# A change to a kernel

A Trainium2 kernel in raw Bass. Each change is traced through the code before it is run; then its result is given, and at the end why.

## The inputs

The reference program's inputs, by name, type and shape:

~~~text
x: float32 [64, 64, 512]
cond_1024: float32 [64, 256]
L0_cond_W3: float32 [256, 512]
L0_cond_b3: float32 [512]
L0_cond_W2: float32 [512, 512]
L0_cond_b2: float32 [512]
L0_ffn_W_base: float32 [512, 512]
L0_ffn_b_base: float32 [512]
L0_ffn_A_s: float32 [512, 16]
L0_ffn_B_s: float32 [16, 512]
L0_ffn_A_r: float32 [6, 512, 16]
L0_ffn_B_r: float32 [6, 16, 512]
L0_ffn_W_router: float32 [512, 6]
L0_ffn_b_router: float32 [6]
~~~

## The kernel

This version passes the check below. Parts that the changes do not touch are left out, as marked.

~~~python
import concourse.bass as bass
from concourse import mybir
from contextlib import ExitStack
def adaln_ffn(nc, x, cond, W3, b3, W2, b2, W_base, b_base, A_s, B_s, A_r, B_r, W_router, b_router, out):
    F32 = mybir.dt.float32
    F32R = mybir.dt.float32r
    ALU = mybir.AluOpType
    ACT = mybir.ActivationFunctionType
    AX = mybir.AxisListType
    P = 128
    B, N, D = x.shape
    Q = cond.shape[1]
    E, _, R = A_r.shape
    KC = D // P
    QC = Q // P
    TG = 512
    TT = TG // P
    BG = TG // N
    NG = B * N // TG
    S = 32
    NQ = P // S
    ONE = E
    SH = 16
    RO = 32
    WARM_LOAD, WARM_W3 = 9, 4
    assert ONE < SH and SH + R <= RO and RO + E * R == P and TT == KC and NG % 2 == 0 and NG >= 4
    x_groups = x.rearrange("b n d -> (b n) d").rearrange("(g t p) d -> g p t d", t=TT, p=P)
    x_quarters = x.rearrange("b n d -> (b n) d").rearrange("(g b i) (q f) -> g q i b f", b=TG // S, i=S, q=NQ)
    out_groups = out.rearrange("b n d -> (b n) d").rearrange("(g t p) d -> g p t d", t=TT, p=P)
    ctx = ExitStack()
    with ctx:
        def sb(name, shape, dt=F32):
            return ctx.enter_context(nc.sbuf_tensor(name, shape, dt))
        def bank(name):
            return ctx.enter_context(nc.psum_tensor(name, [P, 512], F32))
        def sem(name):
            return ctx.enter_context(nc.semaphore(name))
        edge = sb("edge", [P, 480])
        x_nat = [sb(f"x_nat{i}", [P, TT, D]) for i in range(2)]
        x_quart = [sb(f"x_quart{i}", [P, TG // S, KC * S]) for i in range(2)]
        xT = [sb(f"xT{i}", [P, TG]) for i in range(2)]
        out_nat = [sb(f"out_nat{i}", [P, TT, D]) for i in range(2)]
        x1_sum = sb("x1_sum", [P, KC, TG])
        x1_full = sb("x1_full", [P, KC, TG])
        x1_hi = [sb(f"x1_hi{i}", [P, KC, TG], F32R) for i in range(2)]
        x1_lo = [sb(f"x1_lo{i}", [P, KC, TG], F32R) for i in range(2)]
        y_hi = sb("y_hi", [P, KC, TG], F32R)
        y_lo = sb("y_lo", [P, KC, TG], F32R)
        h_sb = sb("h_sb", [P, TG])
        hw_full = sb("hw_full", [P, TG])
        hw_hi = sb("hw_hi", [P, TG], F32R)
        hw_lo = sb("hw_lo", [P, TG], F32R)
        W2_f = sb("W2_f", [P, KC, D])
        Wb_f = sb("Wb_f", [P, KC, D])
        Wd_f = sb("Wd_f", [P, KC, P])
        Wu_f = sb("Wu_f", [P, D])
        W2_hi = sb("W2_hi", [P, KC, D], F32R)
        W2_lo = sb("W2_lo", [P, KC, D], F32R)
        Wb_hi = sb("Wb_hi", [P, KC, D], F32R)
        Wb_lo = sb("Wb_lo", [P, KC, D], F32R)
# ... lines 61 to 68 left out
        vsum_head = sb("vsum_head", [P, KC, BG])
# ... lines 70 to 73 left out
        W3_sb = sb("W3_sb", [P, QC, D])
        cond_sb = sb("cond_sb", [B, Q])
        condT = sb("condT", [P, QC, B])
        qT = sb("qT", [P, KC, B])
        b3_sb = sb("b3_sb", [P, KC])
        b2_sb = sb("b2_sb", [P, KC])
        h_bias = sb("h_bias", [P, 1])
        ident = sb("ident", [P, P])
        earlier = sb("earlier", [P, E, E])
# ... lines 83 to 91 left out
        rden = sb("rden", [P, TT])
        w_full = sb("w_full", [P, TT, E])
        w_nat = sb("w_nat", [P, TT, S])
        w_pack = sb("w_pack", [P, TT, S], F32R)
        wT = sb("wT", [P, P])
        pick_one = sb("pick_one", [S, P])
        m2_ps = [bank(f"m2_ps{t}") for t in range(TT)]
        m1_ps = [bank(f"m1_ps{m}") for m in range(KC - 1)] + [m2_ps[2]]
        hT = bank("hT")
        q_ps = m1_ps
        head_ps = [m2_ps[0], m2_ps[1], m2_ps[3], hT]
        x_loaded = [sem(f"x_loaded{i}") for i in range(2)]
        head_loaded = [sem(f"head_loaded{t}") for t in range(TT)]
        head_turned = sem("head_turned")
        quart_loaded = [sem(f"quart_loaded{i}") for i in range(2)]
        stored = [sem(f"stored{i}") for i in range(2)]
        cond_loaded, W3_loaded, b3_loaded, b2_loaded = sem("cond_loaded"), sem("W3_loaded"), sem("b3_loaded"), sem("b2_loaded")
        W2_loaded = [sem(f"W2_loaded{c}") for c in range(KC)]
        Wb_loaded, Wd_loaded, Wu_loaded = sem("Wb_loaded"), sem("Wd_loaded"), sem("Wu_loaded")
        bias_loaded = sem("bias_loaded")
        idle_ready = sem("idle_ready")
        zeroed, ident_ready, const_ready = sem("zeroed"), sem("ident_ready"), sem("const_ready")
        bias_ready = sem("bias_ready")
        condT_done, condT_copied, q_done, qT_ready = sem("condT_done"), sem("condT_copied"), sem("q_done"), sem("qT_ready")
        W2_hi_ready, Wb_hi_ready, Wd_hi_ready, Wu_hi_ready = sem("W2_hi_ready"), sem("Wb_hi_ready"), sem("Wd_hi_ready"), sem("Wu_hi_ready")
        W2_lo_ready, Wb_lo_ready, Wd_lo_ready, Wu_lo_ready = sem("W2_lo_ready"), sem("Wb_lo_ready"), sem("Wd_lo_ready"), sem("Wu_lo_ready")
        vsum_head_ready = sem("vsum_head_ready")
        xT_ready, vsum_ready, x1_sum_ready, x1_full_ready = sem("xT_ready"), sem("vsum_ready"), sem("x1_sum_ready"), sem("x1_full_ready")
        x1_hi_ready, x1_lo_ready = sem("x1_hi_ready"), sem("x1_lo_ready")
        m1_done, y_full_ready, y_hi_ready, y_lo_ready = sem("m1_done"), sem("y_full_ready"), sem("y_hi_ready"), sem("y_lo_ready")
        h_done, h_ready = sem("h_done"), sem("h_ready")
# ... lines 123 to 128 left out
        GATE_STEPS = 9
        UP_TILES = (2, 0, 1, 3)
        block = ctx.enter_context(nc.Block())
        def per_batch(ap):
            return ap.rearrange("p (b n) -> p b n", n=N)
        def nth(g, par, unit):
            return (g + par) * (unit // 2)
        def turned(g, c):
            return KC * (g - 1) + c + 1
        def steps(eng, step):
            for g in range(3):
                step(g, g % 2)
            with eng.Fori(0, (NG - 4) // 2) as pair:
                for half in range(2):
                    step(pair * 2 + (3 + half), (3 + half) % 2)
            step(NG - 1, (NG - 1) % 2)
        def place(g):
            return tuple(isinstance(g, int) and g == n for n in (0, 1, NG - 1))
        def load_A_r(eng, chunks):
            for k in chunks:
                eng.dma_start(Wd_f[:, k, RO:P].rearrange("p (e r) -> p e r", r=R),
                              A_r[:, k * P:(k + 1) * P, :].rearrange("e p r -> p e r")).then_inc(Wd_loaded, 16)
        @block.sync
        def _(sp):
            def at(groups, g):
                if isinstance(g, int):
                    return groups[g]
                view = groups[bass.ds(g, 1)]
                return view.rearrange("a p t d -> (a p) t d") if len(view.shape) == 4 else \
                    view.rearrange("a q p t d -> (a q) p t d")
            def load_quarters(g, par):
                quarters = at(x_quarters, g)
                for q in range(NQ):
                    sp.dma_start(x_quart[par][q * S:(q + 1) * S, :, :], quarters[q]).then_inc(quart_loaded[par], 16)
            for t in range(TT):
                sp.dma_start(x_nat[0][:, t, :], x_groups[0][:, t, :]).then_inc(head_loaded[t], 16)
            sp.dma_start(W3_sb[:, :, :], W3.rearrange("(k p) d -> p k d", p=P)).then_inc(W3_loaded, 16)
            for c in range(KC):
                sp.dma_start(W2_f[:, c, :], W2.rearrange("(p c) n -> p c n", c=KC)[:, c, :]).then_inc(W2_loaded[c], 16)
            sp.dma_start(Wb_f[:, :, :], W_base.rearrange("(k p) d -> p k d", p=P)).then_inc(Wb_loaded, 16)
            sp.wait_ge(zeroed, 3)
            sp.dma_start(Wd_f[:, :, 0:E], W_router.rearrange("(k p) e -> p k e", p=P)).then_inc(Wd_loaded, 16)
            sp.dma_start(Wd_f[:, :, SH:SH + R], A_s.rearrange("(k p) r -> p k r", p=P)).then_inc(Wd_loaded, 16)
            load_A_r(sp, range(KC // 2, KC))
            load_quarters(1, 1)
            sp.dma_start(b2_sb[:, :], b2.rearrange("(k p) -> p k", p=P), allow_slow_non_contiguous=True).then_inc(b2_loaded, 16)
            sp.wait_ge(zeroed, 4)
            sp.dma_start(Wu_f[ONE:ONE + 1, :], b_base.rearrange("(a d) -> a d", a=1)).then_inc(Wu_loaded, 16)
            sp.dma_start(Wu_f[SH:SH + R, :], B_s).then_inc(Wu_loaded, 16)
            sp.dma_start(Wu_f[RO:P, :], B_r.rearrange("e r d -> (e r) d")).then_inc(Wu_loaded, 16)
            def store(g, par, added=(2, 3, 3, 4)):
                for t in range(TT):
                    sp.wait_ge(out_ready, TT * g + added[t])
                    sp.dma_start(at(out_groups, g)[:, t, :], out_nat[par][:, t, :]).then_inc(stored[par], 16)
            def step(g, par, first=False):
                if not (isinstance(g, int) and g + 2 >= NG):
                    if not first:
                        sp.wait_ge(xT_ready, turned(g, KC - 1))
                    load_quarters(g + 2, par)
                if not first:
                    store(g - 1, 1 - par)
                if not (isinstance(g, int) and g + 1 >= NG):
                    sp.dma_start(x_nat[1 - par][:, :, :], at(x_groups, g + 1)).then_inc(x_loaded[1 - par], 16)
                    sp.wait_ge(wT_ready, g + 1)
                    for q in range(NQ):
                        spread = wT[q * S:q * S + E, :].unsqueeze(1).to_broadcast([E, R, P])
                        sp.dma_start(gatesT[RO:P, q * P:(q + 1) * P], spread).then_inc(gates_spread, 16)
            step(0, 0, first=True)
            with sp.Fori(0, (NG - 4) // 2) as pair:
                for half in range(2):
                    step(pair * 2 + (1 + half), (1 + half) % 2)
            for g in range(NG - 3, NG):
                step(g, g % 2)
            store(NG - 1, (NG - 1) % 2, (1, 2, 3, 4))
            for par in range(2):
                sp.wait_ge(stored[par], 16 * TT * (NG // 2))
        @block.gpsimd
        def _(pool):
            nc.gpsimd.memset(ident[:, :], 0.0).then_inc(zeroed, 1)
            nc.gpsimd.memset(earlier[:, :, :], 1.0).then_inc(zeroed, 1)
            nc.gpsimd.memset(Wd_f[:, :, :], 0.0).then_inc(zeroed, 1)
            nc.gpsimd.memset(Wu_f[:, :], 0.0).then_inc(zeroed, 1)
            pool.wait_ge(zeroed, 2)
            nc.gpsimd.affine_select(out=ident[:, :], in_=ident[:, :], compare_op=ALU.not_equal, fill=1.0,
                                    base=0, pattern=[[-1, P]], channel_multiplier=1).then_inc(ident_ready, 1)
            nc.gpsimd.affine_select(out=earlier[:, :, :], in_=earlier[:, :, :], compare_op=ALU.is_gt, fill=0.0,
                                    base=0, pattern=[[1, E], [-1, E]], channel_multiplier=0).then_inc(const_ready, 1)
            nc.gpsimd.memset(w_pack[:, :, :].bitcast(F32), 0.0).then_inc(pick_step, 1)
            nc.gpsimd.memset(pick_one[:, :], 0.0).then_inc(pick_step, 1)
            nc.gpsimd.memset(w_nat[:, :, :], 0.0).then_inc(const_ready, 1)
            nc.gpsimd.memset(gatesT[0:RO, :], 1.0).then_inc(const_ready, 1)
            nc.gpsimd.memset(w_quads[:, :].bitcast(F32), 0.0).then_inc(const_ready, 1)
            pool.wait_ge(pick_step, 2)
            nc.gpsimd.memset(w_pack[:, :, 2 * E:2 * E + 1].bitcast(F32), 1.0).then_inc(const_ready, 1)
            experts = pick_one[:, RO:P].rearrange("p (e r) -> p e r", r=R)
            nc.gpsimd.affine_select(out=experts, in_=experts, compare_op=ALU.not_equal, fill=1.0,
                                    base=0, pattern=[[-1, E], [0, R]], channel_multiplier=1).then_inc(pick_step, 1)
            nc.gpsimd.affine_select(out=pick_one[:, 0:RO], in_=pick_one[:, 0:RO], compare_op=ALU.not_equal, fill=1.0,
                                    base=-2 * E, pattern=[[0, RO]], channel_multiplier=1).then_inc(pick_step, 1)
            pool.wait_ge(pick_step, 4)
            nc.gpsimd.affine_select(out=experts, in_=experts, compare_op=ALU.not_equal, fill=1.0,
                                    base=-E, pattern=[[-1, E], [0, R]], channel_multiplier=1).then_inc(pick_step, 1)
            def scale(g, c):
                n = KC * g + c
                pool.wait_ge(x1_sum_ready, n + 1)
                pool.wait_ge(x1_lo_ready, n + 1 - KC)
                nc.gpsimd.tensor_tensor(per_batch(x1_full[:, c, :]), per_batch(x1_sum[:, c, :]),
                                        qT[:, c, bass.ds(BG * g, BG)].unsqueeze(2).to_broadcast([P, BG, N]),
                                        ALU.mult).then_inc(x1_full_ready, 1)
            def W_rest(lo, full, hi, ready):
                nc.gpsimd.tensor_tensor(lo, full, hi.bitcast(F32), ALU.subtract).then_inc(ready, 1)
            for c in range(KC):
                pool.wait_ge(W2_hi_ready, c + 1)
                W_rest(W2_lo[:, c, :], W2_f[:, c, :], W2_hi[:, c, :], W2_lo_ready)
            pool.wait_ge(Wd_hi_ready, 1)
            W_rest(Wd_lo[:, :, :], Wd_f[:, :, :], Wd_hi[:, :, :], Wd_lo_ready)
            for k in range(KC):
                pool.wait_ge(Wb_hi_ready, k + 1)
                W_rest(Wb_lo[:, k, :], Wb_f[:, k, :], Wb_hi[:, k, :], Wb_lo_ready)
            scale(1, 0)
            scale(1, 1)
            pool.wait_ge(Wu_hi_ready, 1)
            W_rest(Wu_lo[:, :], Wu_f[:, :], Wu_hi[:, :], Wu_lo_ready)
            for c in range(2, KC):
                scale(1, c)
            with pool.Fori(2, NG) as g:
                for c in range(KC):
                    scale(g, c)
        @block.scalar
        def _(act):
            act.dma_start(cond_sb[:, :], cond).then_inc(cond_loaded, 16)
            act.dma_start(b3_sb[:, :], b3.rearrange("(p c) -> p c", c=KC)).then_inc(b3_loaded, 16)
            act.wait_ge(ident_ready, 1)
            nc.scalar.activation(h_bias[:, :], ident[:, ONE:ONE + 1], ACT.Copy).then_inc(bias_ready, 1)
            act.wait_ge(bias_ready, 1)
            act.dma_start(h_bias[0:E, :], b_router.rearrange("(e a) -> e a", a=1)).then_inc(bias_loaded, 16)
            def x1_split(g, par, c):
                act.wait_ge(x1_full_ready, KC * g + c + 1)
                nc.scalar.activation(x1_hi[par][:, c, :], x1_full[:, c, :], ACT.Copy).then_inc(x1_hi_ready, 1)
            def relu(g, m, first):
                n = KC * g + m
                act.wait_ge(m1_done, n + 1)
                nc.scalar.activation(y_hi[:, m, :], m1_ps[m][:, :], ACT.Relu,
                                     bias=b2_sb[:, m:m + 1]).then_inc(y_hi_ready, 1)
                nc.scalar.activation(m1_ps[m][:, :], m1_ps[m][:, :], ACT.Relu,
                                     bias=b2_sb[:, m:m + 1]).then_inc(y_full_ready, 1)
            act.wait_ge(condT_done, 1)
            nc.scalar.activation(condT[:, :, :], m1_ps[0][:, 0:QC * B].rearrange("p (k b) -> p k b", b=B), ACT.Copy).then_inc(condT_copied, 1)
            act.wait_ge(zeroed, 3)
            load_A_r(act, range(KC // 2))
            act.wait_ge(b3_loaded, 16)
            def q_relu(c):
                act.wait_ge(q_done, c + 1)
                nc.scalar.activation(qT[:, c, :], q_ps[c][:, 0:B], ACT.Relu,
                                     bias=b3_sb[:, c:c + 1]).then_inc(qT_ready, 1)
            def W2_split(c):
                act.wait_ge(W2_loaded[c], 16)
                nc.scalar.activation(W2_hi[:, c, :], W2_f[:, c, :], ACT.Copy).then_inc(W2_hi_ready, 1)
            def x1_split_head(c):
                act.wait_ge(x1_full_ready, c + 1)
                nc.scalar.activation(x1_hi[0][:, c, :], head_ps[c][:, :], ACT.Copy).then_inc(x1_hi_ready, 1)
            q_relu(0)
            W2_split(0)
            q_relu(1)
            x1_split_head(0)
            q_relu(2)
            x1_split_head(1)
            q_relu(3)
            W2_split(1)
            W2_split(2)
            x1_split_head(2)
            W2_split(3)
            act.wait_ge(Wd_loaded, 16 * (2 + KC))
            nc.scalar.activation(Wd_hi[:, :, :], Wd_f[:, :, :], ACT.Copy).then_inc(Wd_hi_ready, 1)
            x1_split_head(3)
            act.wait_ge(Wb_loaded, 16)
            for k in range(KC):
                nc.scalar.activation(Wb_hi[:, k, :], Wb_f[:, k, :], ACT.Copy).then_inc(Wb_hi_ready, 1)
            act.wait_ge(b2_loaded, 16)
            act.wait_ge(bias_loaded, 16)
            def pick_round():
                act.wait_ge(pick_step, 5)
                for q in range(NQ):
                    nc.scalar.activation(pick[q * S:(q + 1) * S, :], pick_one[:, :], ACT.Copy).then_inc(pick_ready, 1)
            def w_spread(g):
                act.wait_ge(wT_ready, NG)
                for q in range(NQ):
                    nc.scalar.activation(w_quads[q * S:(q + 1) * S, q * P:(q + 1) * P], wT[q * S:(q + 1) * S, :],
                                         ACT.Copy).then_inc(w_quads_ready, 1)
            def hw_split(toks, n):
                act.wait_ge(hw_ready, n)
                nc.scalar.activation(hw_hi[:, toks], hw_full[:, toks], ACT.Copy).then_inc(hw_hi_ready, 1)
            act.wait_ge(const_ready, 5)
            def step(g, par):
                first, second, last = place(g)
                def split(c):
                    if not last:
                        x1_split(g + 1, 1 - par, c)
                for m in range(KC):
                    relu(g, m, first)
                    if m == 0 and not first:
                        hw_split(slice(0, TG), g)
                    if not first and m >= (2 if second else 1):
                        split(m - (2 if second else 1))
                if first:
                    act.wait_ge(Wu_loaded, 48)
                    nc.scalar.activation(Wu_hi[:, :], Wu_f[:, :], ACT.Copy).then_inc(Wu_hi_ready, 1)
                    pick_round()
                act.wait_ge(h_done, g + 1)
                if not first:
                    act.wait_ge(logit_ready, g)
                for q in range(NQ):
                    nc.scalar.activation(h_head[q * S:(q + 1) * S, :], hT[0:S, q * P:(q + 1) * P], ACT.Identity,
                                         bias=h_bias[0:S, 0:1]).then_inc(h_head_ready, 1)
                if last:
                    nc.scalar.activation(h_sb[:, :], hT[:, :], ACT.Identity, bias=h_bias[:, 0:1]).then_inc(h_ready, 1)
                if first:
                    split(0)
                    split(1)
                if second:
                    split(2)
                act.wait_ge(logit_ready, g + 1)
                nc.scalar.activation(expo[:, :, :], logit[:, :, :], ACT.Exp).then_inc(expo_ready, 1)
                if first:
                    split(2)
                if last:
                    w_spread(g)
                split(3)
                if last:
                    hw_split(slice(0, TG // 2), g + 1)
                    hw_split(slice(TG // 2, TG), g + 2)
            steps(act, step)
        @block.vector
        def _(dve):
            nc.vector.memset(idle[:, :], 0.0).then_inc(idle_ready, 1)
            def turn_x(g, par, c):
                if c == 0:
                    dve.wait_ge(quart_loaded[par], nth(g, par, 16 * NQ))
                nc.vector.transpose(xT[c % 2][:, :], x_quart[par][:, :, :].rearrange("p b (i c) -> p c b i", c=KC)[:, c]).then_inc(xT_ready, 1)
            def sum_x(g, c):
                dve.wait_ge(xT_ready, turned(g, c))
                nc.vector.tensor_reduce(vsum[c % 2][:, :], per_batch(xT[c % 2][:, :]), AX.X,
                                        ALU.add).then_inc(vsum_ready, 1)
            def add_sum(g, c):
                dve.wait_ge(vsum_ready, turned(g, c))
                dve.wait_ge(x1_full_ready, KC * g + c + 1 - KC)
                nc.vector.scalar_tensor_tensor(
                    out=per_batch(x1_sum[:, c, :]), in0=per_batch(xT[c % 2][:, :]), scalar=float(N),
                    in1=vsum[c % 2][:, :].unsqueeze(2).to_broadcast([P, BG, N]),
                    op0=ALU.mult, op1=ALU.add).then_inc(x1_sum_ready, 1)
            def x1_rest(g, par, c):
                dve.wait_ge(x1_hi_ready, KC * g + c + 1)
                nc.vector.tensor_tensor(x1_lo[par][:, c, :], x1_full[:, c, :],
                                        x1_hi[par][:, c, :].bitcast(F32), ALU.subtract).then_inc(x1_lo_ready, 1)
            def y_rest(g, m):
                dve.wait_ge(y_full_ready, KC * g + m + 1)
                nc.vector.tensor_tensor(y_lo[:, m, :], m1_ps[m][:, :],
                                        y_hi[:, m, :].bitcast(F32), ALU.subtract).then_inc(y_lo_ready, 1)
            def sum_head(c):
                dve.wait_ge(head_turned, c + 1)
                nc.vector.tensor_reduce(vsum_head[:, c, :], per_batch(head_ps[c][:, :]), AX.X,
                                        ALU.add).then_inc(vsum_head_ready, 1)
                dve.wait_ge(vsum_head_ready, c + 1)
                nc.vector.scalar_tensor_tensor(
                    out=per_batch(head_ps[c][:, :]), in0=per_batch(head_ps[c][:, :]), scalar=float(N),
                    in1=vsum_head[:, c, :].unsqueeze(2).to_broadcast([P, BG, N]),
                    op0=ALU.mult, op1=ALU.add).then_inc(x1_sum_ready, 1)
            def scale_head(c):
                dve.wait_ge(qT_ready, c + 1)
                dve.wait_ge(x1_sum_ready, c + 1)
                nc.vector.tensor_tensor(per_batch(head_ps[c][:, :]), per_batch(head_ps[c][:, :]),
                                        qT[:, c, 0:BG].unsqueeze(2).to_broadcast([P, BG, N]),
                                        ALU.mult).then_inc(x1_full_ready, 1)
            def rest_head(c):
                dve.wait_ge(x1_hi_ready, c + 1)
                nc.vector.tensor_tensor(x1_lo[0][:, c, :], head_ps[c][:, :],
                                        x1_hi[0][:, c, :].bitcast(F32), ALU.subtract).then_inc(x1_lo_ready, 1)
            sum_head(0)
            sum_head(1)
            scale_head(0)
            scale_head(1)
            rest_head(0)
            sum_head(2)
            scale_head(2)
            rest_head(1)
            sum_head(3)
            scale_head(3)
            rest_head(2)
            rest_head(3)
            dve.wait_ge(const_ready, 5)
            def rank_experts(g):
                done = GATE_STEPS * g
                dve.wait_ge(h_head_ready, NQ * (g + 1))
                nc.vector.transpose(h_nat[:, :, :], h_head[:, :].rearrange("p (b i) -> p b i", i=S)).then_inc(gate_step, 1)
                dve.wait_ge(gate_step, done + 1)
                nc.vector.tensor_reduce(lmax[:, :], gate_logits, AX.X, ALU.max).then_inc(gate_step, 1)
                dve.wait_ge(gate_step, done + 2)
                nc.vector.tensor_tensor(logit[:, :, :], gate_logits,
                                        lmax[:, :].unsqueeze(2).to_broadcast([P, TT, E]),
                                        ALU.subtract).then_inc(logit_ready, 1)
                dve.wait_ge(logit_ready, g + 1)
                nc.vector.tensor_tensor(diff[:, :, :, :],
                                        logit[:, :, :].unsqueeze(2).to_broadcast([P, TT, E, E]),
                                        logit[:, :, :].unsqueeze(3).to_broadcast([P, TT, E, E]),
                                        ALU.subtract).then_inc(gate_step, 1)
                dve.wait_ge(gate_step, done + 3)
                flat = "p t e j -> p t (e j)"
                nc.vector.scalar_tensor_tensor(
                    out=tie[:, :, :, :].rearrange(flat), in0=diff[:, :, :, :].rearrange(flat), scalar=0.0,
                    in1=earlier[:, :, :].rearrange("p e j -> p (e j)").unsqueeze(1).to_broadcast([P, TT, E * E]),
                    op0=ALU.is_ge, op1=ALU.mult).then_inc(gate_step, 1)
                dve.wait_ge(gate_step, done + 4)
                nc.vector.scalar_tensor_tensor(
                    out=beats[:, :, :, :].rearrange(flat), in0=diff[:, :, :, :].rearrange(flat), scalar=0.0,
                    in1=tie[:, :, :, :].rearrange(flat), op0=ALU.is_gt, op1=ALU.max).then_inc(gate_step, 1)
                dve.wait_ge(gate_step, done + 5)
                nc.vector.tensor_reduce(rank[:, :, :], beats[:, :, :, :], AX.X, ALU.add).then_inc(gate_step, 1)
            def gates(g, last):
                done = GATE_STEPS * g
                dve.wait_ge(expo_ready, g + 1)
                nc.vector.tensor_reduce(den[:, :], expo[:, :, :], AX.X, ALU.add).then_inc(gate_step, 1)
                dve.wait_ge(gate_step, done + 7)
                nc.vector.scalar_tensor_tensor(out=expo_top[:, :, :], in0=rank[:, :, :], scalar=1.5,
# ... lines 452 to 467 left out
            def weigh(g):
                if not (isinstance(g, int) and g == 0):
                    dve.wait_ge(hw_hi_ready, g)
                dve.wait_ge(gates_spread, 16 * NQ * (g + 1))
                nc.vector.scalar_tensor_tensor(out=hw_full[:, :], in0=hT[:, :], scalar=h_bias[:, 0:1],
                                               in1=gatesT[:, :], op0=ALU.add, op1=ALU.mult).then_inc(hw_ready, 1)
            def weigh_last(toks):
                dve.wait_ge(hw_hi_ready, NG - 1)
                dve.wait_ge(h_ready, 1)
                dve.wait_ge(gates_done, 1)
                nc.vector.tensor_tensor(hw_full[:, toks], hT[:, toks], h_sb[:, toks], ALU.mult).then_inc(hw_ready, 1)
            def hw_rest(toks, n):
                dve.wait_ge(hw_hi_ready, n)
                nc.vector.tensor_tensor(hw_lo[:, toks], hw_full[:, toks], hw_hi[:, toks].bitcast(F32),
                                        ALU.subtract).then_inc(hw_lo_ready, 1)
# ... lines 483 to 496 left out
                def turn(*chunks):
                    for c in () if last else chunks:
                        turn_x(g + 1, 1 - par, c)
                def total(*chunks):
                    for c in () if last else chunks:
                        sum_x(g + 1, c)
                        add_sum(g + 1, c)
                def rest(*chunks):
                    for c in () if last else chunks:
                        x1_rest(g + 1, 1 - par, c)
                def weigh_before():
                    weigh(g - 1)
                def hw_rest_before():
                    hw_rest(slice(0, TG), g)
# ... lines 511 to 578 left out
        def _(pe):
            def keep_warm(n):
                for _ in range(n):
                    nc.tensor.matmul(m2_ps[2][:, :], idle[:, 0:P], idle[:, :], start=True, stop=True)
            pe.wait_ge(idle_ready, 1)
            keep_warm(WARM_LOAD)
            pe.wait_ge(ident_ready, 1)
            pe.wait_ge(cond_loaded, 16)
            for k in range(QC):
                last = nc.tensor.transpose(m1_ps[0][:, k * B:(k + 1) * B], cond_sb[:, k * P:(k + 1) * P], ident[0:B, 0:B])
            last.then_inc(condT_done, 1)
            for t in range(TT):
                pe.wait_ge(head_loaded[t], 16)
                for c in range(KC):
                    turn = nc.tensor.transpose(head_ps[c][:, t * P:(t + 1) * P],
                                               x_nat[0][:, t, :].rearrange("p (f c) -> p c f", c=KC)[:, c], ident[:, :])
                    if t == TT - 1:
                        turn.then_inc(head_turned, 1)
            keep_warm(WARM_W3)
            def product(psum, terms, start, stop):
                for i, (lhsT, rhs) in enumerate(terms):
                    mm = nc.tensor.matmul(psum, lhsT, rhs, start=start and i == 0,
                                          stop=stop and i == len(terms) - 1)
                return mm
            def m1(g, par, m):
# ... lines 604 to 606 left out
                for k in range(KC):
                    if m == 0:
                        pe.wait_ge(x1_lo_ready, KC * g + k + 1)
                    mm = product(m1_ps[m][:, :], [(W2_hi[:, k, cols], x1_hi[par][:, k, :]),
                                                 (W2_hi[:, k, cols], x1_lo[par][:, k, :]),
                                                 (W2_lo[:, k, cols], x1_hi[par][:, k, :])], k == 0, k == KC - 1)
                mm.then_inc(m1_done, 1)
            def q(c):
                for k in range(QC):
                    mm = nc.tensor.matmul(q_ps[c][:, 0:B], W3_sb[:, k, :].rearrange("p (f c) -> p c f", c=KC)[:, c],
                                          condT[:, k, :], start=(k == 0), stop=(k == QC - 1))
                mm.then_inc(q_done, 1)
            def m1_first():
                def chunk(m, k, W, x1):
                    return nc.tensor.matmul(m1_ps[m][:, :], W[:, k, m * P:(m + 1) * P], x1[0][:, k, :],
                                            start=k == 0 and W is W2_hi and x1 is x1_hi,
                                            stop=k == KC - 1 and x1 is x1_lo)
                for k in range(KC // 2):
                    pe.wait_ge(x1_hi_ready, k + 1)
                    pe.wait_ge(W2_hi_ready, k + 1)
                    for m in range(KC):
                        if k == 0:
                            pe.wait_ge(qT_ready, m + 1)
                        chunk(m, k, W2_hi, x1_hi)
                    pe.wait_ge(W2_lo_ready, k + 1)
                    for m in range(KC):
                        chunk(m, k, W2_lo, x1_hi)
                    pe.wait_ge(x1_lo_ready, k + 1)
                    for m in range(KC):
                        chunk(m, k, W2_hi, x1_lo)
                for tiles in ((0, 1), (2, 3)):
                    for k in range(KC // 2, KC):
                        pe.wait_ge(x1_hi_ready, k + 1)
                        pe.wait_ge(W2_lo_ready, k + 1)
                        for m in tiles:
                            chunk(m, k, W2_hi, x1_hi)
                            chunk(m, k, W2_lo, x1_hi)
                            pe.wait_ge(x1_lo_ready, k + 1)
                            last = chunk(m, k, W2_hi, x1_lo)
                            if k == KC - 1:
                                last.then_inc(m1_done, 1)
            def h(g, k, first):
                if k == 0 and first:
                    pe.wait_ge(Wd_lo_ready, 1)
                elif k == 0:
                    pe.wait_ge(hw_ready, g)
                pe.wait_ge(y_hi_ready, KC * g + k + 1)
                product(hT[:, :], [(Wd_hi[:, k, :], y_hi[:, k, :]),
                                   (Wd_lo[:, k, :], y_hi[:, k, :])], k == 0, False)
                pe.wait_ge(y_lo_ready, KC * g + k + 1)
                mm = product(hT[:, :], [(Wd_hi[:, k, :], y_lo[:, k, :])], False, k == KC - 1)
                if k == KC - 1:
                    mm.then_inc(h_done, 1)
            def m2(t, k, first):
                toks = slice(t * P, (t + 1) * P)
                if first and t == 0:
                    pe.wait_ge(Wb_lo_ready, k + 1)
                product(m2_ps[t][:, :], [(y_hi[:, k, toks], Wb_hi[:, k, :]),
                                        (y_hi[:, k, toks], Wb_lo[:, k, :]),
                                        (y_lo[:, k, toks], Wb_hi[:, k, :])], k == 0, False)
            def up(tiles, n):
                for i, t in enumerate(tiles):
                    toks = slice(t * P, (t + 1) * P)
                    if i == 0:
                        pe.wait_ge(hw_hi_ready, n)
                    product(m2_ps[t][:, :], [(hw_hi[:, toks], Wu_hi[:, :]),
                                            (hw_hi[:, toks], Wu_lo[:, :])], False, False)
                    if i == 0:
                        pe.wait_ge(hw_lo_ready, n)
                    product(m2_ps[t][:, :], [(hw_lo[:, toks], Wu_hi[:, :])], False, True).then_inc(m2_done, 1)
            def expand():
                pe.wait_ge(pick_ready, NQ)
                pe.wait_ge(h_ready, 1)
                pe.wait_ge(w_quads_ready, NQ)
                nc.tensor.matmul(hT[:, :], pick[:, :], w_quads[:, :], start=True, stop=True).then_inc(gates_done, 1)
            pe.wait_ge(W3_loaded, 16)
            pe.wait_ge(condT_copied, 1)
            for c in range(KC):
                q(c)
            def step(g, par):
                first, second, last = place(g)
                if first:
                    m1_first()
                else:
                    for m in range(KC - 1):
                        m1(g, par, m)
                    up(UP_TILES, g)
                    m1(g, par, KC - 1)
                for k in range(KC - 1):
                    h(g, k, first)
                    if first:
                        m2(0, k, first)
                if not first:
                    pe.wait_ge(out_ready, TT * (g - 1) + 2)
                    m2(0, 0, first)
                    m2(0, 1, first)
                h(g, KC - 1, first)
                if not first:
                    m2(0, 2, first)
                m2(0, 3, first)
                if not first:
                    pe.wait_ge(out_ready, TT * g)
                others = [(t, k) for t in range(1, TT) for k in range(KC)]
                if not last:
                    for t, k in others:
                        m2(t, k, first)
                    if first:
                        pe.wait_ge(Wu_lo_ready, 1)
                else:
                    for t, k in others[:-3]:
                        m2(t, k, first)
                    expand()
                    for t, k in others[-3:]:
                        m2(t, k, first)
                    up(range(TT // 2), g + 1)
                    up(range(TT // 2, TT), g + 2)
            steps(pe, step)
_INS = ['x', 'cond_1024', 'L0_cond_W3', 'L0_cond_b3', 'L0_cond_W2', 'L0_cond_b2', 'L0_ffn_W_base', 'L0_ffn_b_base',
        'L0_ffn_A_s', 'L0_ffn_B_s', 'L0_ffn_A_r', 'L0_ffn_B_r', 'L0_ffn_W_router', 'L0_ffn_b_router']
_OUTS = [((64, 64, 512), 'float32')]
def kernel(**inputs):
# ... lines 728 to 733 left out
    for name in _INS:
        a = _np.ascontiguousarray(inputs[name])
        arrays[f"in_{name}_dram"] = a
        args.append(nc.dram_tensor(f"in_{name}_dram", a.shape, _mybir.dt.from_np(a.dtype), kind="ExternalInput").ap())
    for i, (shape, dtype) in enumerate(_OUTS):
        dt = _mybir.dt.from_np(_np.dtype(dtype))
        args.append(nc.dram_tensor(f"out_{i}_dram", shape, dt, kind="ExternalOutput").ap())
# ... lines 741 to 744 left out
~~~

## The check

Each version is built for the chip and then run in the instruction-level simulator with its race detector on. The run must end, and the outputs must be finite and agree with the reference within bounds. A version can fail by a data race, a semaphore race, a deadlock, NaN or inf, wrong values, a read of memory that it has not written, or a refusal by the build. The simulator fills memory that was never written with NaN and refuses most reads of bytes that still belong to an earlier tile. The race detector takes semaphore waits and drains, with what follows from them, as order. Queue order serves between TensorE's matmuls and transposes, except in the row-tile case below; on another engine it does not order a compute instruction's write after an earlier compute instruction's read, whatever the distance. It also counts as data races, when nothing orders them, two engines on one PSUM bank and 32-partition quadrant, reads included; two matmuls from different row tiles of one tiling mode into one bank and quadrant; and two Pool instructions in which different Q7 cores both read or both write the same 16 partitions, the cores being counted from each operand's start partition. A wait on an engine's compute instruction covers its earlier compute instructions. Most reads of SBUF or PSUM bytes last written under another tensor's name are refused, padding included.

## Change 1, to the kernel above

~~~diff
--- before.py
+++ after.py
@@ -22,7 +22,7 @@
     ONE = E
     SH = 16
     RO = 32
-    WARM_LOAD, WARM_W3 = 9, 4
+    WARM_LOAD, WARM_COND, WARM_SUM = 7, 1, 4
     assert ONE < SH and SH + R <= RO and RO + E * R == P and TT == KC and NG % 2 == 0 and NG >= 4
     x_groups = x.rearrange("b n d -> (b n) d").rearrange("(g t p) d -> g p t d", t=TT, p=P)
     x_quarters = x.rearrange("b n d -> (b n) d").rearrange("(g b i) (q f) -> g q i b f", b=TG // S, i=S, q=NQ)
@@ -43,6 +43,7 @@
         x1_sum = sb("x1_sum", [P, KC, TG])
         x1_full = sb("x1_full", [P, KC, TG])
         x1_hi = [sb(f"x1_hi{i}", [P, KC, TG], F32R) for i in range(2)]
+        q_nat = x1_full[0:B, 0, :].rearrange("b (c f) -> b c f", c=KC)
         x1_lo = [sb(f"x1_lo{i}", [P, KC, TG], F32R) for i in range(2)]
         y_hi = sb("y_hi", [P, KC, TG], F32R)
         y_lo = sb("y_lo", [P, KC, TG], F32R)
@@ -98,14 +99,14 @@
         m2_ps = [bank(f"m2_ps{t}") for t in range(TT)]
         m1_ps = [bank(f"m1_ps{m}") for m in range(KC - 1)] + [m2_ps[2]]
         hT = bank("hT")
-        q_ps = m1_ps
+        q_ps, qT_ps = m1_ps[1], m1_ps[2]
         head_ps = [m2_ps[0], m2_ps[1], m2_ps[3], hT]
         x_loaded = [sem(f"x_loaded{i}") for i in range(2)]
         head_loaded = [sem(f"head_loaded{t}") for t in range(TT)]
         head_turned = sem("head_turned")
         quart_loaded = [sem(f"quart_loaded{i}") for i in range(2)]
         stored = [sem(f"stored{i}") for i in range(2)]
-        cond_loaded, W3_loaded, b3_loaded, b2_loaded = sem("cond_loaded"), sem("W3_loaded"), sem("b3_loaded"), sem("b2_loaded")
+        cond_loaded, W3_loaded, b3_loaded, b2_loaded = sem("cond_loaded"), [sem(f"W3_loaded{k}") for k in range(QC)], sem("b3_loaded"), sem("b2_loaded")
         W2_loaded = [sem(f"W2_loaded{c}") for c in range(KC)]
         Wb_loaded, Wd_loaded, Wu_loaded = sem("Wb_loaded"), sem("Wd_loaded"), sem("Wu_loaded")
         bias_loaded = sem("bias_loaded")
@@ -113,6 +114,7 @@
         zeroed, ident_ready, const_ready = sem("zeroed"), sem("ident_ready"), sem("const_ready")
         bias_ready = sem("bias_ready")
         condT_done, condT_copied, q_done, qT_ready = sem("condT_done"), sem("condT_copied"), sem("q_done"), sem("qT_ready")
+        q_copied, q_turned, half_sum_ready = sem("q_copied"), sem("q_turned"), sem("half_sum_ready")
         W2_hi_ready, Wb_hi_ready, Wd_hi_ready, Wu_hi_ready = sem("W2_hi_ready"), sem("Wb_hi_ready"), sem("Wd_hi_ready"), sem("Wu_hi_ready")
         W2_lo_ready, Wb_lo_ready, Wd_lo_ready, Wu_lo_ready = sem("W2_lo_ready"), sem("Wb_lo_ready"), sem("Wd_lo_ready"), sem("Wu_lo_ready")
         vsum_head_ready = sem("vsum_head_ready")
@@ -160,18 +162,18 @@
                 quarters = at(x_quarters, g)
                 for q in range(NQ):
                     sp.dma_start(x_quart[par][q * S:(q + 1) * S, :, :], quarters[q]).then_inc(quart_loaded[par], 16)
+            for k in range(QC):
+                sp.dma_start(W3_sb[:, k, :], W3[k * P:(k + 1) * P, :]).then_inc(W3_loaded[k], 16)
             for t in range(TT):
                 sp.dma_start(x_nat[0][:, t, :], x_groups[0][:, t, :]).then_inc(head_loaded[t], 16)
-            sp.dma_start(W3_sb[:, :, :], W3.rearrange("(k p) d -> p k d", p=P)).then_inc(W3_loaded, 16)
             for c in range(KC):
                 sp.dma_start(W2_f[:, c, :], W2.rearrange("(p c) n -> p c n", c=KC)[:, c, :]).then_inc(W2_loaded[c], 16)
             sp.dma_start(Wb_f[:, :, :], W_base.rearrange("(k p) d -> p k d", p=P)).then_inc(Wb_loaded, 16)
             sp.wait_ge(zeroed, 3)
             sp.dma_start(Wd_f[:, :, 0:E], W_router.rearrange("(k p) e -> p k e", p=P)).then_inc(Wd_loaded, 16)
             sp.dma_start(Wd_f[:, :, SH:SH + R], A_s.rearrange("(k p) r -> p k r", p=P)).then_inc(Wd_loaded, 16)
-            load_A_r(sp, range(KC // 2, KC))
+            load_A_r(sp, range(KC))
             load_quarters(1, 1)
-            sp.dma_start(b2_sb[:, :], b2.rearrange("(k p) -> p k", p=P), allow_slow_non_contiguous=True).then_inc(b2_loaded, 16)
             sp.wait_ge(zeroed, 4)
             sp.dma_start(Wu_f[ONE:ONE + 1, :], b_base.rearrange("(a d) -> a d", a=1)).then_inc(Wu_loaded, 16)
             sp.dma_start(Wu_f[SH:SH + R, :], B_s).then_inc(Wu_loaded, 16)
@@ -240,11 +242,15 @@
             for c in range(KC):
                 pool.wait_ge(W2_hi_ready, c + 1)
                 W_rest(W2_lo[:, c, :], W2_f[:, c, :], W2_hi[:, c, :], W2_lo_ready)
+            def Wb_rest(k):
+                pool.wait_ge(Wb_hi_ready, k + 1)
+                W_rest(Wb_lo[:, k, :], Wb_f[:, k, :], Wb_hi[:, k, :], Wb_lo_ready)
+            Wb_rest(0)
+            Wb_rest(1)
             pool.wait_ge(Wd_hi_ready, 1)
             W_rest(Wd_lo[:, :, :], Wd_f[:, :, :], Wd_hi[:, :, :], Wd_lo_ready)
-            for k in range(KC):
-                pool.wait_ge(Wb_hi_ready, k + 1)
-                W_rest(Wb_lo[:, k, :], Wb_f[:, k, :], Wb_hi[:, k, :], Wb_lo_ready)
+            Wb_rest(2)
+            Wb_rest(3)
             scale(1, 0)
             scale(1, 1)
             pool.wait_ge(Wu_hi_ready, 1)
@@ -258,6 +264,7 @@
         def _(act):
             act.dma_start(cond_sb[:, :], cond).then_inc(cond_loaded, 16)
             act.dma_start(b3_sb[:, :], b3.rearrange("(p c) -> p c", c=KC)).then_inc(b3_loaded, 16)
+            act.dma_start(b2_sb[:, :], b2.rearrange("(k p) -> p k", p=P), allow_slow_non_contiguous=True).then_inc(b2_loaded, 16)
             act.wait_ge(ident_ready, 1)
             nc.scalar.activation(h_bias[:, :], ident[:, ONE:ONE + 1], ACT.Copy).then_inc(bias_ready, 1)
             act.wait_ge(bias_ready, 1)
@@ -274,12 +281,10 @@
                                      bias=b2_sb[:, m:m + 1]).then_inc(y_full_ready, 1)
             act.wait_ge(condT_done, 1)
             nc.scalar.activation(condT[:, :, :], m1_ps[0][:, 0:QC * B].rearrange("p (k b) -> p k b", b=B), ACT.Copy).then_inc(condT_copied, 1)
-            act.wait_ge(zeroed, 3)
-            load_A_r(act, range(KC // 2))
             act.wait_ge(b3_loaded, 16)
             def q_relu(c):
-                act.wait_ge(q_done, c + 1)
-                nc.scalar.activation(qT[:, c, :], q_ps[c][:, 0:B], ACT.Relu,
+                act.wait_ge(q_turned, c + 1)
+                nc.scalar.activation(qT[:, c, :], qT_ps[:, c * B:(c + 1) * B], ACT.Relu,
                                      bias=b3_sb[:, c:c + 1]).then_inc(qT_ready, 1)
             def W2_split(c):
                 act.wait_ge(W2_loaded[c], 16)
@@ -287,23 +292,24 @@
             def x1_split_head(c):
                 act.wait_ge(x1_full_ready, c + 1)
                 nc.scalar.activation(x1_hi[0][:, c, :], head_ps[c][:, :], ACT.Copy).then_inc(x1_hi_ready, 1)
-            q_relu(0)
+            def Wb_split(k):
+                nc.scalar.activation(Wb_hi[:, k, :], Wb_f[:, k, :], ACT.Copy).then_inc(Wb_hi_ready, 1)
+            for c in range(KC):
+                q_relu(c)
             W2_split(0)
-            q_relu(1)
             x1_split_head(0)
-            q_relu(2)
+            for c in range(1, KC):
+                W2_split(c)
             x1_split_head(1)
-            q_relu(3)
-            W2_split(1)
-            W2_split(2)
+            act.wait_ge(Wb_loaded, 16)
+            Wb_split(0)
+            Wb_split(1)
             x1_split_head(2)
-            W2_split(3)
+            Wb_split(2)
+            Wb_split(3)
             act.wait_ge(Wd_loaded, 16 * (2 + KC))
             nc.scalar.activation(Wd_hi[:, :, :], Wd_f[:, :, :], ACT.Copy).then_inc(Wd_hi_ready, 1)
             x1_split_head(3)
-            act.wait_ge(Wb_loaded, 16)
-            for k in range(KC):
-                nc.scalar.activation(Wb_hi[:, k, :], Wb_f[:, k, :], ACT.Copy).then_inc(Wb_hi_ready, 1)
             act.wait_ge(b2_loaded, 16)
             act.wait_ge(bias_loaded, 16)
             def pick_round():
@@ -384,17 +390,23 @@
                 dve.wait_ge(y_full_ready, KC * g + m + 1)
                 nc.vector.tensor_tensor(y_lo[:, m, :], m1_ps[m][:, :],
                                         y_hi[:, m, :].bitcast(F32), ALU.subtract).then_inc(y_lo_ready, 1)
-            def sum_head(c):
-                dve.wait_ge(head_turned, c + 1)
-                nc.vector.tensor_reduce(vsum_head[:, c, :], per_batch(head_ps[c][:, :]), AX.X,
+            def q_copy(chunks):
+                dve.wait_ge(q_done, 1)
+                nc.vector.tensor_copy(q_nat[:, chunks, :],
+                                      q_ps[0:B, :].rearrange("b (f c) -> b c f", c=KC)[:, chunks]).then_inc(q_copied, 1)
+            def sum_head(c, half, n):
+                toks, some = slice(half * (TG // 2), (half + 1) * (TG // 2)), slice(half * (BG // 2), (half + 1) * (BG // 2))
+                dve.wait_ge(head_turned, KC * half + c + 1)
+                nc.vector.tensor_reduce(vsum_head[:, c, some], per_batch(head_ps[c][:, toks]), AX.X,
                                         ALU.add).then_inc(vsum_head_ready, 1)
-                dve.wait_ge(vsum_head_ready, c + 1)
+                dve.wait_ge(vsum_head_ready, n)
                 nc.vector.scalar_tensor_tensor(
-                    out=per_batch(head_ps[c][:, :]), in0=per_batch(head_ps[c][:, :]), scalar=float(N),
-                    in1=vsum_head[:, c, :].unsqueeze(2).to_broadcast([P, BG, N]),
-                    op0=ALU.mult, op1=ALU.add).then_inc(x1_sum_ready, 1)
+                    out=per_batch(head_ps[c][:, toks]), in0=per_batch(head_ps[c][:, toks]), scalar=float(N),
+                    in1=vsum_head[:, c, some].unsqueeze(2).to_broadcast([P, BG // 2, N]),
+                    op0=ALU.mult, op1=ALU.add).then_inc(half_sum_ready if half == 0 else x1_sum_ready, 1)
             def scale_head(c):
                 dve.wait_ge(qT_ready, c + 1)
+                dve.wait_ge(half_sum_ready, c + 1)
                 dve.wait_ge(x1_sum_ready, c + 1)
                 nc.vector.tensor_tensor(per_batch(head_ps[c][:, :]), per_batch(head_ps[c][:, :]),
                                         qT[:, c, 0:BG].unsqueeze(2).to_broadcast([P, BG, N]),
@@ -403,17 +415,23 @@
                 dve.wait_ge(x1_hi_ready, c + 1)
                 nc.vector.tensor_tensor(x1_lo[0][:, c, :], head_ps[c][:, :],
                                         x1_hi[0][:, c, :].bitcast(F32), ALU.subtract).then_inc(x1_lo_ready, 1)
-            sum_head(0)
-            sum_head(1)
+            q_copy(slice(0, 1))
+            q_copy(slice(1, KC))
+            sum_head(0, 0, 1)
+            sum_head(1, 0, 2)
+            sum_head(0, 1, 3)
             scale_head(0)
+            sum_head(1, 1, 4)
+            rest_head(0)
             scale_head(1)
-            rest_head(0)
-            sum_head(2)
+            sum_head(2, 0, 5)
+            sum_head(2, 1, 6)
+            rest_head(1)
             scale_head(2)
-            rest_head(1)
-            sum_head(3)
+            sum_head(3, 0, 7)
+            sum_head(3, 1, 8)
+            rest_head(2)
             scale_head(3)
-            rest_head(2)
             rest_head(3)
             dve.wait_ge(const_ready, 5)
             def rank_experts(g):
@@ -587,14 +605,26 @@
             for k in range(QC):
                 last = nc.tensor.transpose(m1_ps[0][:, k * B:(k + 1) * B], cond_sb[:, k * P:(k + 1) * P], ident[0:B, 0:B])
             last.then_inc(condT_done, 1)
-            for t in range(TT):
-                pe.wait_ge(head_loaded[t], 16)
-                for c in range(KC):
-                    turn = nc.tensor.transpose(head_ps[c][:, t * P:(t + 1) * P],
-                                               x_nat[0][:, t, :].rearrange("p (f c) -> p c f", c=KC)[:, c], ident[:, :])
-                    if t == TT - 1:
-                        turn.then_inc(head_turned, 1)
-            keep_warm(WARM_W3)
+            def turn_head(tiles):
+                for t in tiles:
+                    pe.wait_ge(head_loaded[t], 16)
+                    for c in range(KC):
+                        turn = nc.tensor.transpose(head_ps[c][:, t * P:(t + 1) * P],
+                                                   x_nat[0][:, t, :].rearrange("p (f c) -> p c f", c=KC)[:, c], ident[:, :])
+                        if t % 2 == 1:
+                            turn.then_inc(head_turned, 1)
+            keep_warm(WARM_COND)
+            pe.wait_ge(condT_copied, 1)
+            for k in range(QC):
+                pe.wait_ge(W3_loaded[k], 16)
+                q = nc.tensor.matmul(q_ps[0:B, :], condT[:, k, :], W3_sb[:, k, :], start=(k == 0), stop=(k == QC - 1))
+            q.then_inc(q_done, 1)
+            turn_head(range(TT // 2))
+            for c in range(KC):
+                pe.wait_ge(q_copied, min(c + 1, 2))
+                nc.tensor.transpose(qT_ps[:, c * B:(c + 1) * B], q_nat[:, c, :], ident[0:B, 0:B]).then_inc(q_turned, 1)
+            turn_head(range(TT // 2, TT))
+            keep_warm(WARM_SUM)
             def product(psum, terms, start, stop):
                 for i, (lhsT, rhs) in enumerate(terms):
                     mm = nc.tensor.matmul(psum, lhsT, rhs, start=start and i == 0,
@@ -611,22 +641,17 @@
                                                  (W2_hi[:, k, cols], x1_lo[par][:, k, :]),
                                                  (W2_lo[:, k, cols], x1_hi[par][:, k, :])], k == 0, k == KC - 1)
                 mm.then_inc(m1_done, 1)
-            def q(c):
-                for k in range(QC):
-                    mm = nc.tensor.matmul(q_ps[c][:, 0:B], W3_sb[:, k, :].rearrange("p (f c) -> p c f", c=KC)[:, c],
-                                          condT[:, k, :], start=(k == 0), stop=(k == QC - 1))
-                mm.then_inc(q_done, 1)
             def m1_first():
                 def chunk(m, k, W, x1):
                     return nc.tensor.matmul(m1_ps[m][:, :], W[:, k, m * P:(m + 1) * P], x1[0][:, k, :],
                                             start=k == 0 and W is W2_hi and x1 is x1_hi,
                                             stop=k == KC - 1 and x1 is x1_lo)
-                for k in range(KC // 2):
+                for k in range(KC - 1):
                     pe.wait_ge(x1_hi_ready, k + 1)
                     pe.wait_ge(W2_hi_ready, k + 1)
                     for m in range(KC):
-                        if k == 0:
-                            pe.wait_ge(qT_ready, m + 1)
+                        if k == 0 and m == 2:
+                            pe.wait_ge(qT_ready, KC)
                         chunk(m, k, W2_hi, x1_hi)
                     pe.wait_ge(W2_lo_ready, k + 1)
                     for m in range(KC):
@@ -634,17 +659,14 @@
                     pe.wait_ge(x1_lo_ready, k + 1)
                     for m in range(KC):
                         chunk(m, k, W2_hi, x1_lo)
-                for tiles in ((0, 1), (2, 3)):
-                    for k in range(KC // 2, KC):
-                        pe.wait_ge(x1_hi_ready, k + 1)
-                        pe.wait_ge(W2_lo_ready, k + 1)
-                        for m in tiles:
-                            chunk(m, k, W2_hi, x1_hi)
-                            chunk(m, k, W2_lo, x1_hi)
-                            pe.wait_ge(x1_lo_ready, k + 1)
-                            last = chunk(m, k, W2_hi, x1_lo)
-                            if k == KC - 1:
-                                last.then_inc(m1_done, 1)
+                k = KC - 1
+                pe.wait_ge(x1_hi_ready, k + 1)
+                pe.wait_ge(W2_lo_ready, k + 1)
+                for m in range(KC):
+                    chunk(m, k, W2_hi, x1_hi)
+                    chunk(m, k, W2_lo, x1_hi)
+                    pe.wait_ge(x1_lo_ready, k + 1)
+                    chunk(m, k, W2_hi, x1_lo).then_inc(m1_done, 1)
             def h(g, k, first):
                 if k == 0 and first:
                     pe.wait_ge(Wd_lo_ready, 1)
@@ -679,10 +701,6 @@
                 pe.wait_ge(h_ready, 1)
                 pe.wait_ge(w_quads_ready, NQ)
                 nc.tensor.matmul(hT[:, :], pick[:, :], w_quads[:, :], start=True, stop=True).then_inc(gates_done, 1)
-            pe.wait_ge(W3_loaded, 16)
-            pe.wait_ge(condT_copied, 1)
-            for c in range(KC):
-                q(c)
             def step(g, par):
                 first, second, last = place(g)
                 if first:
~~~

### Trace

1. Hunks, in order.
- Constants: `WARM_LOAD, WARM_COND, WARM_SUM = 7, 1, 4`.
- New view `q_nat` on `x1_full[0:B, 0, :]`, shape [64, 4, 128].
- `q_ps` becomes `m1_ps[1]`; the new `qT_ps` is `m1_ps[2]`.
- `W3_loaded` becomes a list of QC semaphores; new `q_copied`, `q_turned`, `half_sum_ready`.
- SP: W3 is loaded by chunk before the head; all of `A_r` goes on SP; the `b2` load leaves SP.
- Pool: `Wb_rest(0,1)`, then Wd, then `Wb_rest(2,3)`.
- ACT: issues the `b2` load; drops `wait_ge(zeroed, 3)` and `load_A_r`; `q_relu` reads `qT_ps` after `q_turned`; the splits are reordered.
- DVE: new `q_copy`; `sum_head` works by half; `scale_head` gains a wait; new order.
- PE: new q matmuls, `turn_head` in two halves, four q transposes between them, `keep_warm`.
- PE: `q(c)` removed with its two waits; `m1_first` regrouped, its `qT_ready` wait changed.

2. Sizes. B=64, N=64, D=512, KC=TT=4, BG=8, NG=8. With the input named `cond_1024`, Q=1024 and QC=8, so `QC * B` = 512 fills `m1_ps[0]`. Banks: `m2_ps[0..3]`, `m1_ps[0..2]`, `hT`, eight as before. `head_ps` = [`m2_ps[0]`, `m2_ps[1]`, `m2_ps[3]`, `hT`]. No SBUF tensor is added.

3. Loads. `Wd_loaded` gets 2 + 4 DMAs, all on SP after `sp.wait_ge(zeroed, 3)`, total 96 = `16 * (2 + KC)`. ACT's dropped `zeroed` wait guarded only the removed `load_A_r`. Each `W3_loaded[k]` has one DMA and one wait at 16. `b2_loaded` is still waited at 16 before `relu`.

4. The q matmul. `matmul(q_ps[0:B, :], condT[:, k, :], W3_sb[:, k, :], start=(k == 0), ...)`: lhsT [128, 64], rhs [128, 512], output [64, 512] fp32 in one bank. `pe.wait_ge(condT_copied, 1)` and `W3_loaded[k]` precede it, so the two removed waits are restored here. `q_copy` waits `q_done` 1 and writes `q_nat[b, c, f] = q[b, 4f + c]`. The transpose gives `qT_ps[f, c*64 + b]`, feature 4f + c, which matches `b3.rearrange("(p c) -> p c")` and the old `W3_sb` view. The two copies write disjoint columns of `x1_full`. `q_copied` 1 guards c=0; 2 guards c=1, 2, 3. The layout holds.

5. The q transposes against `q_relu`. PE runs
`pe.wait_ge(q_copied, min(c + 1, 2))` then `transpose(qT_ps[:, c * B:(c + 1) * B], ...).then_inc(q_turned, 1)`.
ACT runs `act.wait_ge(q_turned, c + 1)` then reads `qT_ps[:, c * B:(c + 1) * B]`.
- c=0: PE writes columns 0:64 of `m1_ps[2]`, partitions 0–127; `q_turned` = 1. ACT reads columns 0:64, partitions 0–127.
- c=1: PE waits `q_copied` 2 only and writes columns 64:128 of the same bank, all four quadrants.
- c=2, c=3: columns 128:192 and 192:256, behind the same wait, which is already met.

Is ACT's read for c=0 ordered against PE's write for c=1? PE's write follows `q_copied` 2, from a DVE copy that waited only on `q_done`. DVE has not waited on `qT_ready` by then; its first such wait is in `scale_head(0)`, later. ACT's read follows `q_turned` 1, which covers transpose 0 alone. No wait links the two in either direction. Before the change each `q_relu(c)` read its own bank `q_ps[c]`. The Trainium skill, page "PSUM — Partial Sum Buffer", states that two engines on one bank and quadrant collide even on disjoint columns, and the check counts that as a data race. So `q_relu(0)` races transposes 1–3, `q_relu(1)` races 2–3, and `q_relu(2)` races 3.

6. The head halves. `head_turned` is incremented at t=1 (values 1–4 for c=0..3) and at t=3 (values 5–8). `sum_head(c, half, n)` waits `KC * half + c + 1`.
- `sum_head(0, 0, 1)` waits 1, reads columns 0:256 of `m2_ps[0]` and writes them in place, all 128 partitions.
- `turn_head(range(2, 4))` writes columns 256:512 of that bank. Its waits are `head_loaded[t]` and, earlier, `q_copied` 2.

Does `q_copied` 2 cover the sum? Both `q_copy` calls come before `sum_head(0, 0, 1)` on DVE, so it covers nothing of it. DVE's wait on 1 does not reach the transposes at t=2, 3. DVE and PE are therefore unordered on `m2_ps[0]`. `sum_head(1, 0, 2)` waits 2 and has the same conflict on `m2_ps[1]`. `sum_head(2, 0, 5)` waits 3 but comes after `sum_head(1, 1, 4)`, which waited 6; the t=3 write to `m2_ps[3]` gives 7, not yet waited, so it is open too. Likewise `sum_head(3, 0, 7)` follows a wait of 7 while `hT`'s last write gives 8. That is a second family of bank conflicts.

7. Counts on DVE. `vsum_head_ready` n runs 1..8 in issue order, each met by the reduce just before it. `half_sum_ready` and `x1_sum_ready` each get one increment per c in order 0..3, so `x1_sum_ready` ends the head at 4, as Pool's `scale(1, 0)` expects with n + 1 = 5. `vsum_head[:, c, some]` is [128, 4] against `per_batch` of 256 tokens, 4 batches. These agree.

8. `m1_first` and the reused banks. Chunk m=1 overwrites `q_ps` after `x1_hi_ready` 1, and PE has already waited `q_copied` 2, covering both DVE reads. Chunk m=2 waits `qT_ready` 4, covering all four ACT reads of `qT_ps`. Chunk m=0 follows `condT_copied`. Chunk m=3 writes `m2_ps[2]` after `keep_warm`, TensorE to TensorE. `start` is set at k=0, `stop` at k=3, and `m1_done` counts 1–4 by m. At k=3, `W2_lo_ready` 4 follows `W2_hi_ready` 4 through Pool. This part is closed.

9. `q_nat` reuse. Pool's `scale(1, 0)` writes `x1_full[:, 0, :]` after `x1_sum_ready` 5, from DVE code after `scale_head(3)`, which waited `qT_ready` 4, hence `q_turned` 4. All PE reads of `q_nat` are covered.

10. A cycle? The q transposes need `q_copied`, first on DVE, which needs `q_done`, earlier on PE. ACT's four `q_relu` calls need only those transposes. `x1_split_head(c)` needs `scale_head(c)`, which follows `rest_head(c-1)`, which needs `x1_split_head(c-1)`; ACT issues them in order 0..3. Pool's `Wb_rest(0,1)` need `Wb_split(0,1)`, issued after `x1_split_head(1)` with no wait on Pool. PE's `W2_lo_ready` waits are met first in Pool's order. The chain runs through. The DVE `step`, `gates` and `add_x` bodies are partly left out and are not judged.

11. Weighing. Steps 5 and 6 each give pairs of engines on one PSUM bank and quadrant with no semaphore order, and the order is missing on every schedule. The earliest candidates are DVE's `sum_head(0, 0, 1)` against the second `turn_head` on `m2_ps[0]`, and ACT's `q_relu(0)` against transposes 1–3 on `m1_ps[2]`; both are of one kind and come in the head, before any output. Operands, counts and layouts are sound. The run is expected to fail with a data race, a PSUM bank conflict.

Verdict before the run: it fails with a data race (chance of passing: 4 in 100).

### Result

The version failed with a data race.

~~~text
PsumBankConflict: PSUM bank conflict (core 0): DVE READ(m2_ps0) and the earlier PE WRITE(m2_ps0) both use PSUM bank 0, partitions 0-31, and nothing orders them: the earlier instruction is PE instruction #29 and engine DVE is only synchronized with PE instructions through #17.
Prior Instruction I-1350 :  PE Matmult wait:S[head_loaded3]>=16 out=[dt.float32@m2_ps0_set+384:[[512, 128], [1, 128]]] in=[dt.float32@ident_set:[[128, 128], [1, 128]], dt.float32@x_nat0_set+1536:[[2048, 128], [4, 128]]] start_tensor_calc=True stop_tensor_calc=True is_transpose=True tile_size=(128, 128) tile_position=(0, 0)  update:S[head_turned]++1
Current Instruction I-682 : DVE TensorReduce wait:S[head_turned]>=1 out=[dt.float32@vsum_head_set:[[32, 128], [1, 4]]] in=[dt.float32@m2_ps0_set:[[512, 128], [64, 4], [1, 64]]] op=AluOpType.add axis=AxisListType.X  update:S[vsum_head_ready]++1
~~~

## Trying a fix

Step 6 found it: `sum_head(0, 0, 1)` waits for `head_turned` 1, PE instruction #17, while the t=3 transpose into `m2_ps0` columns 384:512 is #29, twelve later. This repair waits for each bank's t=3 transpose, and for step 5's `qT_ps` conflict it waits for all four transposes.

~~~diff
--- before.py
+++ after.py
@@ -284,5 +284,5 @@
             act.wait_ge(b3_loaded, 16)
             def q_relu(c):
-                act.wait_ge(q_turned, c + 1)
+                act.wait_ge(q_turned, KC)
                 nc.scalar.activation(qT[:, c, :], qT_ps[:, c * B:(c + 1) * B], ACT.Relu,
                                      bias=b3_sb[:, c:c + 1]).then_inc(qT_ready, 1)
@@ -397,5 +397,5 @@
             def sum_head(c, half, n):
                 toks, some = slice(half * (TG // 2), (half + 1) * (TG // 2)), slice(half * (BG // 2), (half + 1) * (BG // 2))
-                dve.wait_ge(head_turned, KC * half + c + 1)
+                dve.wait_ge(head_turned, KC + c + 1)
                 nc.vector.tensor_reduce(vsum_head[:, c, some], per_batch(head_ps[c][:, toks]), AX.X,
                                         ALU.add).then_inc(vsum_head_ready, 1)
~~~

`head_turned` reaches 5 to 8 at t=3, so each half sum follows PE's last head write to its bank. `q_turned` 4 puts every `q_relu` after the last write to `qT_ps`; PE returns to that bank only behind `qT_ready` 4. No cycle arises, since both `q_copy` calls precede the sums and the PE work needs nothing from the sums or `q_relu`. A fault hidden in left-out lines or in the reordered splits is the remaining risk, and a small one. Chance of passing: 90 in 100.

The patched version passed the check.

The pass shows that the two waits together clear the check; no run tested the `q_turned` line alone, and the patched version was not run on a chip. The patch cures both bank conflicts. It gives up the start of each half-0 sum ahead of its bank's t=3 transpose, and the overlap of `q_relu(0)` with the later q transposes. A repair need not take the form of a wait on DVE: with all four half-0 sums placed first, a PE wait for them before the second `turn_head` would order those pairs too. The forecast's "the PE work needs nothing from the sums or `q_relu`" holds only through `turn_head`: `m1_first` waits for `qT_ready` and `x1_hi_ready`.

## Why change 1 failed

The Trainium skill, page "PSUM — Partial Sum Buffer", gives the rule: two engines on one bank and quadrant collide even on disjoint columns. Before the change `head_turned` rose only at `t == TT - 1`, after the bank's last head transpose, and each `q_relu(c)` read a bank of its own. A chip would be harmed when the accesses overlap: the page reports status 1004 and wrong reads.

The trace in hindsight. Step 6 decided it: it named the reported pair. A figure in step 2 does not hold.

Step 11 left open which conflict is met first; the message settles it for `m2_ps0`. The second fault, step 5's `q_relu` against later transposes into `qT_ps`, is in no message, so no run confirms it; the patched version does not have it, since each `q_relu` waits for `q_turned` 4.

Step 2 took Q=1024 from an input's name, and the message's numbering speaks against it: the transpose at t=1, c=0 is TensorE instruction 7 + QC + 1 + QC + 4 + 1 = 13 + 2·QC, so #17 gives QC=2 and Q=256, and `QC * B` does not fill `m1_ps[0]`. The verdict did not need that figure. Step 10's absence of a cycle agrees with the patched version, which ran to its end with longer waits in the head.

To carry over. When a PSUM tile is split into column halves so that a reader can start early, check which bank each half lies in: every TensorE write to that bank and quadrant must be ordered before the read or after it, whichever columns it writes. The same holds for any two accesses by two different engines to one bank and quadrant.
